# Stacked attention and feed-forward layers over 32 batches in fp32

A Trainium2 kernel in raw Bass, and a series of changes to it. Each change is traced through the code, then its result is given.

Each attention layer runs as a software pipeline over steps -4 to 32, in which the tensor, scalar, vector and gpsimd engines each work on several batches in one step. Scores have PSUM banks of their own, while projections, transposed probabilities, weighted values and the output projection share a ring of four banks filled in the sequence given by `order`, with `ending` for step 31 of a wide layer. The `filled` and `emptied` semaphores count fills and copies per emptying engine, so every engine must follow the ring's sequence. Other semaphores, such as `exp_ready`, `inverted`, `divided` and `shifted`, order the softmax: the scalar engine takes exponentials, the vector engine maxima and reciprocals, and in wide layers gpsimd divides the probabilities in place. The feed-forward layer pipelines groups of two batches in the same way.

## The inputs

The reference program's inputs, by name, type and shape:

~~~text
x: float32 [32, 128, 128]
ctx_768: float32 [32, 128, 96]
L0_xattn_ln1_g: float32 [128]
L0_xattn_ln1_b: float32 [128]
L0_xattn_Wq1: float32 [128, 1024]
L0_xattn_Wk1: float32 [128, 1024]
L0_xattn_Wv1: float32 [128, 1024]
L0_xattn_Wo1: float32 [1024, 128]
L0_xattn_bo1: float32 [128]
L0_xattn_ln2_g: float32 [128]
L0_xattn_ln2_b: float32 [128]
L0_xattn_Wq2: float32 [128, 1024]
L0_xattn_Wk2: float32 [96, 1024]
L0_xattn_Wv2: float32 [96, 1024]
L0_xattn_Wo2: float32 [1024, 128]
L0_xattn_bo2: float32 [128]
L0_xattn_ln3_g: float32 [128]
L0_xattn_ln3_b: float32 [128]
L0_xattn_Wp: float32 [128, 1024]
L0_xattn_bp: float32 [1024]
L0_xattn_Wf2: float32 [512, 128]
L0_xattn_bf2: float32 [128]
L1_xattn_Wq: float32 [128, 128]
L1_xattn_bq: float32 [128]
L1_xattn_Wk: float32 [96, 128]
L1_xattn_bk: float32 [128]
L1_xattn_Wv: float32 [96, 128]
L1_xattn_bv: float32 [128]
L1_xattn_Wo: float32 [128, 128]
L1_xattn_bo: float32 [128]
L1_xattn_ln_g: float32 [128]
L1_xattn_ln_b: float32 [128]
L1_xattn_W1: float32 [128, 512]
L1_xattn_b1: float32 [512]
L1_xattn_W2: float32 [512, 128]
L1_xattn_b2: float32 [128]
L2_xattn_Wq: float32 [128, 1024]
L2_xattn_Wk: float32 [96, 1024]
L2_xattn_Wv: float32 [96, 1024]
L2_xattn_Wo: float32 [1024, 128]
L2_xattn_bo: float32 [128]
L2_xattn_gamma: float32 [128]
L2_xattn_beta: float32 [128]
L3_xattn_Wq: float32 [128, 128]
L3_xattn_Wk: float32 [128, 96]
L3_xattn_Wv: float32 [128, 96]
L3_xattn_Wo: float32 [128, 128]
L3_xattn_bo: float32 [128]
~~~

## The kernel

This version passes the check below. Parts that the changes do not touch are left out, as marked.

~~~python
from contextlib import ExitStack
import concourse.bass as bass
from concourse import mybir
FP32 = mybir.dt.float32
ALU = mybir.AluOpType
ACT = mybir.ActivationFunctionType
AX = mybir.AxisListType
BATCHES, TOKENS, DIM = 32, 128, 128
CTX = 96
HEADS = 16
WIDE = 64
NARROW = DIM // HEADS
INNER = HEADS * WIDE
EPS = 1e-5
FF_HIDDEN = 4 * DIM
BANK = 512
SLOT_HEADS = 8
class At:
    def __init__(self, n, i=None):
        self.n, self.i = n, i
    def plus(self, k):
        return At(self.n + k, self.i)
# ... lines 23 to 27 left out
    def index(self):
        return self.times(1)
class Ring:
    BANKS = 4
    def __init__(self, order, steps, batches, other_orders):
        self.batches = batches
        self.nth, self.fill, self.at_fill = {}, {}, []
# ... lines 35 to 49 left out
    def bank(self, name, at):
        return self.fill[name, at.n] % self.BANKS
    def before(self, name, at):
# ... lines 53 to 56 left out
        return engine, (base if at.i is None else at.i * self.per_step[engine] + base)
def pipeline(engine, step, first, last, steady_first, steady_last, before_loop=lambda: None):
    count = (steady_last - steady_first + 1) // 2 * 2
    for t in range(first, steady_first):
# ... lines 61 to 66 left out
    for t in range(steady_first + count, last + 1):
        step(At(t))
def build(nc, a, out):
    ctx = ExitStack()
    with ctx:
        def sb(name, shape):
            return ctx.enter_context(nc.sbuf_tensor(name, shape, FP32))
        def sem(name):
            return ctx.enter_context(nc.semaphore(name))
# ... lines 76 to 79 left out
        W = {}
# ... lines 81 to 114 left out
        def column(v):
            return v.rearrange("(p a) -> p a", a=1)
# ... lines 117 to 129 left out
            def _(sp):
                load(sp, "x_early", x[:, 0:early, :], x_dram[:, 0:early, :])
                load_norm(sp, "L0a_in", "ln1", "L0_xattn_ln1_g", "L0_xattn_ln1_b")
                for w in ("q", "k"):
                    load(sp, "L0a_in", W["L0a", w][:, :], a[f"L0_xattn_W{w}1"])
            @block.gpsimd
            def _(pool):
                nc.gpsimd.memset(ident[:, :], 0.0).then_inc(consts_ready, 1)
                pool.wait_ge(consts_ready, 1)
                nc.gpsimd.affine_select(out=ident[:, :], in_=ident[:, :], compare_op=ALU.not_equal, fill=1.0,
                                        base=0, pattern=[[-1, 128]], channel_multiplier=1).then_inc(consts_ready, 1)
                nc.gpsimd.memset(minus_half[:, :], -0.5).then_inc(consts_ready, 1)
                nc.gpsimd.memset(eps[:, :], EPS).then_inc(consts_ready, 1)
                pool.wait_ge(consts_ready, 4)
# ... lines 144 to 176 left out
        with nc.sbuf_tensor("ctx_rows", [TOKENS, BATCHES, CTX], FP32) as ctx_rows:
# ... lines 178 to 183 left out
            with ExitStack() as work:
                banks = work.enter_context(nc.psum_tensor("setup_banks", [128, 8, BANK], FP32))
                block = work.enter_context(nc.Block())
                @block.gpsimd
                def _(pool):
                    nc.gpsimd.memset(ctxT[ones_row:ones_row + 1, :, :], 1.0).then_inc(mask_ready, 1)
                    pool.wait_ge(mask_ready, 1)
                    nc.gpsimd.memset(head_mask[:, :], 1.0).then_inc(mask_ready, 1)
                    steps = 2
                    for lo in (0, 64):
                        for base, sign in ((0, 1), (NARROW - 1, -1)):
                            pool.wait_ge(mask_ready, steps)
                            part = head_mask[lo:lo + 64, :]
                            nc.gpsimd.affine_select(out=part, in_=part, compare_op=ALU.is_ge, fill=0.0, base=base,
                                                    pattern=[[-NARROW * sign, SLOT_HEADS]],
                                                    channel_multiplier=sign).then_inc(mask_ready, 1)
                            steps += 1
                    pool.wait_ge(mask_ready, steps)
                @block.tensor
                def _(pe):
                    pe.wait_ge(loaded["ctx"], 16)
                    for n in range(BATCHES // 4):
                        if n >= 4:
                            pe.wait_ge(ctx_bank_copied, n - 3)
                        for k in range(4):
                            last = nc.tensor.transpose(banks[0:CTX, 4 + n % 4, 128 * k:128 * k + 128],
                                                       ctx_rows[:, 4 * n + k, :], ident[:, :])
                        last.then_inc(ctx_bank_full, 1)
                    pe.wait_ge(loaded["L3"], 16 * 5)
                    for n, (w, cols) in enumerate((("q", DIM), ("k", CTX), ("v", CTX), ("o", DIM))):
                        nc.tensor.transpose(banks[0:cols, n, 0:DIM], W["L3", w][:, 0:cols],
                                            ident[:, :]).then_inc(w3_bank_full, 1)
# ... lines 216 to 219 left out
                def _(dve):
                    for n in range(0, BATCHES // 4, 2):
                        dve.wait_ge(ctx_bank_full, n + 1)
                        if n:
                            dve.wait_ge(ctx_bank_copied, n)
                        nc.vector.tensor_copy(*copy_ctx(n)).then_inc(ctx_bank_copied, 1)
                    for n, (w, rows) in enumerate((("q", DIM), ("k", CTX), ("v", CTX), ("o", DIM))):
                        dve.wait_ge(w3_bank_full, n + 1)
                        nc.vector.tensor_copy(W["L3", w + "T"][0:rows, :], banks[0:rows, n, 0:DIM])
                @block.scalar
                def _(act):
                    for n in range(1, BATCHES // 4, 2):
                        act.wait_ge(ctx_bank_full, n + 1)
                        act.wait_ge(ctx_bank_copied, n)
                        nc.scalar.activation(*copy_ctx(n), ACT.Copy).then_inc(ctx_bank_copied, 1)
# ... lines 235 to 239 left out
        with nc.sbuf_tensor("y", [TOKENS, BATCHES, DIM], FP32) as y:
            attention(nc, "L1", x, y, ctxT, W["L1", "q"], W["L1", "k"], W["L1", "v"], W["L1", "o"],
                      ident, minus_half, eps, bias["L1"], None, head=NARROW, kv_rows=CTX + 1, scale=NARROW ** -0.5,
                      waits=[(loaded["L1"], loads["L1"])], q_bias=bq, head_mask=head_mask)
            feed_forward(nc, "L1ff", x, y, w1, w2, b1, bias["L1ff"], norm["L1_ln"], ident, minus_half, eps, gated=False,
                         waits=[(loaded["L1"], loads["L1"])])
        attention(nc, "L2", x, x, ctxT, W["L2", "q"], W["L2", "k"], W["L2", "v"], W["L2", "o"],
                  ident, minus_half, eps, bias["L2"], norm["L2_ln"], head=WIDE, kv_rows=CTX, scale=1.0,
                  out_scale=WIDE ** -0.5, waits=[(loaded["L2"], loads["L2"])])
        attention(nc, "L3", x, x, ctxT, W["L3", "qT"], W["L3", "kT"], W["L3", "vT"], W["L3", "oT"],
                  ident, minus_half, eps, bias["L3"], None, head=NARROW, kv_rows=CTX, scale=NARROW ** -0.5,
                  waits=[(loaded["L3"], loads["L3"])], head_mask=head_mask, store=(out_dram, stored))
def attention(nc, layer, x, dst, ctxT, wq, wk, wv, wo, ident, minus_half, eps, bias_o, norm, *, head, kv_rows,
              scale, waits, q_bias=None, head_mask=None, out_scale=1.0, late_weights=None, late_x=None,
              sync_program=None, store=None):
    wide = head == WIDE
    residual = dst is x
    self_attention = ctxT is None
    if wide:
        order = [("Wo", -1, "dve"), ("T0", 0, "act"), ("T1", 0, "act"), ("q0", 2, "act"), ("k0", 2, "act"),
                 ("PV0", 0, "dve"), ("T2", 0, "act"), ("T3", 0, "act"), ("q1", 2, "act"), ("k1", 2, "act"),
                 ("v0", 1, "act"), ("v1", 1, "act"), ("hT", 3, "dve"), ("PV1", 0, "dve")]
    else:
        order = [("PV0", -1, "dve"), ("hT", 3, "dve"), ("qk", 2, "act"), ("T0", 0, "act"), ("T1", 0, "act"),
                 ("Wo", -1, "dve"), ("T2", 0, "act"), ("T3", 0, "act"), ("v0", 1, "act"), ("iT", 0, "act")]
    first, last = -4, BATCHES
    steady_first, steady_last = 3, BATCHES - 5
    ending = [("Wo", -1, "dve")] + [(f"T{n}", 0, "act") for n in range(4)] + [("PV0", 0, "dve"), ("PV1", 0, "dve")]
    ring = Ring(order, range(first, last + 1), BATCHES, {BATCHES - 1: ending} if wide else {})
    chunks = INNER // 128
    half_rows = 64
    last_v = "v1" if wide else "v0"
    PROBS_0 = 1 if wide else 2
    GROUP = 4
    QUAD = DIM // 4
    SKEW = QUAD + NARROW
    def here(at, lag):
        return 0 <= at.n + lag < BATCHES
    with ExitStack() as ctx:
        def sb(name, shape):
            return ctx.enter_context(nc.sbuf_tensor(f"{layer}_{name}", shape, FP32))
        def sem(name):
            return ctx.enter_context(nc.semaphore(f"{layer}_{name}"))
        rows_h = sb("rows_h", [TOKENS, DIM])
        hT = sb("hT", [DIM, 2, TOKENS])
        cT = None if self_attention else sb("cT", [kv_rows, 2, TOKENS])
        if wide:
            qT = sb("qT", [128, 2, chunks, TOKENS])
            kT = sb("kT", [128, 2, chunks, TOKENS])
            v = sb("v", [TOKENS, 2, INNER])
            oT = sb("oT", [128, chunks, TOKENS])
        else:
# ... lines 292 to 311 left out
        scores = ctx.enter_context(nc.psum_tensor(f"{layer}_scores", [TOKENS, 2, 2, GROUP, TOKENS], FP32))
        ring_banks = ctx.enter_context(nc.psum_tensor(f"{layer}_ring", [128, Ring.BANKS, BANK], FP32))
        filled = {"act": sem("ring_filled_act"), "dve": sem("ring_filled_dve")}
        emptied = {"act": sem("ring_emptied_act"), "dve": sem("ring_emptied_dve")}
        if norm is not None:
            stats_ready, moments_ready = sem("stats_ready"), sem("moments_ready")
            var_ready, rstd_ready = sem("var_ready"), sem("rstd_ready")
        rows_h_ready = sem("rows_h_ready")
        if not self_attention:
            cT_ready = sem("cT_ready")
        if residual:
# ... lines 323 to 329 left out
        inverted = [sem("inverted_0"), sem("inverted_1")]
        if wide:
            divided = sem("divided")
        else:
# ... lines 334 to 339 left out
        def bank(name, at):
            return ring_banks[:, ring.bank(name, at), :]
        def await_filled(engine, name, at):
            engine.wait_ge(filled[ring.engine[name]], ring.count(name, at))
        def await_emptied(engine, name, at):
            engine.wait_ge(emptied[ring.engine[name]], ring.count(name, at))
        def steps(engine, step):
            def before_loop():
                if late_x:
                    engine.wait_ge(*late_x)
            pipeline(engine, step, first, last, steady_first, steady_last, before_loop)
        if sync_program is not None:
            block.sync(sync_program)
        @block.tensor
        def _(pe):
# ... lines 355 to 361 left out
            def filled_by(instruction, name):
                instruction.then_inc(filled[ring.engine[name]], 1)
            def score(at, s):
                p = at.n % 2
                if wide:
                    await_emptied(pe, f"q{s}", at)
                    await_emptied(pe, f"k{s}", at)
                else:
                    pe.wait_ge(keys_apart, at.times(1, 1))
                if at.n >= 1 and s == 1:
                    pe.wait_ge(shifted, at.times(1, 0))
                for i in range(GROUP if wide else 1):
                    for r in range(2):
                        if at.n >= 1 and s == 0 and i == 0:
                            pe.wait_ge(exp_ready[0], at.times(2, r - 1))
                        part = slice(half_rows * r, half_rows * (r + 1))
                        if wide:
                            c = GROUP * s + i
                            to, q, k = scores[:, s, r, i, :], qT[part, p, c, :], kT[part, p, c, :]
                        else:
                            to, q = scores[:, s, r, :, :], qT[part, p, :]
                            k = k_apart[part, p, GROUP * s:GROUP * (s + 1), :]
                        last = nc.tensor.matmul(to, q, k, start=True, stop=True, tile_position=(half_rows * r, 0))
                last.then_inc(scores_full[s], 1)
            def transpose_probs(at, n):
                s, r = divmod(n, 2)
                if r == 0:
                    if wide:
                        pe.wait_ge(divided, at.times(2, s + 1))
                    else:
                        pe.wait_ge(exp_ready[s], at.times(2, 2) if s == 0 else at.times(1, 1))
                to = start_fill(f"T{n}", at)
                for i in range(GROUP):
                    last = nc.tensor.transpose(to[:, TOKENS * i:TOKENS * (i + 1)], slot_probs(at, s)[:, GROUP * r + i, :],
                                               ident[:, :])
                filled_by(last, f"T{n}")
# ... lines 398 to 404 left out
            def await_kv_source(at):
                if not self_attention:
                    pe.wait_ge(cT_ready, at.times(1, 1))
            def kv_source(at):
                return (hT if self_attention else cT)[0:kv_rows, at.n % 2, :]
            def queries_keys(at, n):
                if n == 0:
                    await_emptied(pe, "hT", at)
                    await_kv_source(at)
                if wide:
                    project_T(f"q{n}", at, wq, hT[:, at.n % 2, :], DIM, n)
                    project_T(f"k{n}", at, wk, kv_source(at), kv_rows, n)
                else:
                    to = start_fill("qk", at)
                    nc.tensor.matmul(to[:, 0:TOKENS], wq[:, :], hT[:, at.n % 2, :], start=True, stop=True)
                    filled_by(nc.tensor.matmul(to[:, TOKENS:2 * TOKENS], wk[0:kv_rows, :], kv_source(at),
                                               start=True, stop=True), "qk")
            def values(at, n):
                if late_weights and at.n == 0 and n == 0:
                    pe.wait_ge(*late_weights)
                to = start_fill(f"v{n}", at)
                cols = BANK if wide else DIM
                filled_by(nc.tensor.matmul(to[:, 0:cols], kv_source(at), wv[0:kv_rows, cols * n:cols * (n + 1)],
                                           start=True, stop=True), f"v{n}")
            def weigh_wide(at, s):
                if s == 0:
                    await_emptied(pe, last_v, at)
                await_emptied(pe, f"T{2 * s + 1}", at)
                to = start_fill(f"PV{s}", at)
                for i in range(GROUP):
                    for r in range(2):
                        h = 2 * (GROUP * s + i) + r
                        last = nc.tensor.matmul(to[WIDE * r:WIDE * (r + 1), TOKENS * i:TOKENS * (i + 1)],
                                                v[:, at.n % 2, WIDE * h:WIDE * (h + 1)],
                                                probsT[:, SLOT_HEADS * s + GROUP * r + i, :],
                                                start=True, stop=True, tile_position=(0, WIDE * r))
                filled_by(last, f"PV{s}")
            def weigh_narrow(at):
                await_emptied(pe, last_v, at)
                await_emptied(pe, "T3", at)
                to = start_fill("PV0", at)
                for j in range(4):
                    for g in range(4):
                        r, s = divmod(g, 2)
                        last = nc.tensor.matmul(to[QUAD * g:QUAD * (g + 1), 0:TOKENS],
                                                v[:, at.n % 2, g, QUAD * j:QUAD * (j + 1)],
                                                probsT[:, SLOT_HEADS * s + GROUP * r + j, :],
                                                start=j == 0, stop=j == 3, tile_position=(0, QUAD * g))
                filled_by(last, "PV0")
            def transpose_inverses(at):
                pe.wait_ge(inv_wide_ready, at.times(1, 1))
                filled_by(nc.tensor.transpose(start_fill("iT", at)[:, 0:TOKENS],
                                              inv_wide[:, at.n % 2, :, :].rearrange("p h d -> p (h d)"),
                                              ident[:, :]), "iT")
            def transpose_h(at):
                pe.wait_ge(rows_h_ready, at.times(1, 1))
                filled_by(nc.tensor.transpose(start_fill("hT", at)[:, 0:TOKENS], rows_h[:, :], ident[:, :]), "hT")
            def project_out(at):
                await_emptied(pe, "PV0", at)
                to = start_fill("Wo", at)
                pieces = chunks if wide else 1
                for c in range(pieces):
                    if c == GROUP:
                        await_emptied(pe, "PV1", at)
                    w = wo[:, c, :] if wide else wo[:, :]
                    last = nc.tensor.matmul(to[:, 0:DIM], oT[:, c, :], w, start=c == 0, stop=c == pieces - 1)
                filled_by(last, "Wo")
            def wide_step(t):
                ending = not here(t, 2)
                if here(t, 1):
                    score(t.plus(1), 0)
                if here(t, -1):
                    project_out(t.plus(-1))
                if here(t, 0):
                    transpose_probs(t, 0)
                    transpose_probs(t, 1)
                if here(t, 2):
                    queries_keys(t.plus(2), 0)
                if ending and here(t, 1):
                    score(t.plus(1), 1)
                if here(t, 0) and here(t, 1):
                    weigh_wide(t, 0)
                if not ending and here(t, 1):
                    score(t.plus(1), 1)
                if here(t, 0):
                    transpose_probs(t, 2)
                    transpose_probs(t, 3)
                if here(t, 2):
                    queries_keys(t.plus(2), 1)
                if here(t, 1):
                    values(t.plus(1), 0)
                    values(t.plus(1), 1)
                if here(t, 3):
                    transpose_h(t.plus(3))
                if here(t, 0) and not here(t, 1):
                    weigh_wide(t, 0)
                if here(t, 0):
                    weigh_wide(t, 1)
            def narrow_step(t):
                if here(t, 1) and here(t, 0):
                    score(t.plus(1), 0)
                if here(t, -1):
                    weigh_narrow(t.plus(-1))
                if here(t, 3):
                    transpose_h(t.plus(3))
                if here(t, 2):
                    queries_keys(t.plus(2), 0)
                if here(t, 1) and not here(t, 0):
                    score(t.plus(1), 0)
                if here(t, 0):
                    transpose_probs(t, 0)
                    transpose_probs(t, 1)
                if here(t, -1):
                    project_out(t.plus(-1))
                if here(t, 1):
                    score(t.plus(1), 1)
                if here(t, 0):
                    transpose_probs(t, 2)
                    transpose_probs(t, 3)
                if here(t, 1):
                    values(t.plus(1), 0)
                if here(t, 0):
                    transpose_inverses(t)
            steps(pe, wide_step if wide else narrow_step)
        @block.scalar
        def _(act):
            nc.scalar.activation(table_loader[:, :], eps[:, :], ACT.Exp)
            def copied(to, src):
                nc.scalar.activation(to, src, ACT.Copy).then_inc(emptied["act"], 1)
            def exponentiate_0(at, r):
                if r == 0:
                    act.wait_ge(neg_max_ready, at.times(1, 1))
                    if at.n >= 1:
                        act.wait_ge(inverted[0], at.times(1, 0))
                for i in range(GROUP):
                    n = GROUP * r + i
                    done = nc.scalar.activation(slot_probs(at, 0)[:, n, :], scores[:, 0, r, i, :], ACT.Exp, scale=scale,
                                                bias=neg_max[:, n:n + 1], accum_out=sums[:, r, 0, i:i + 1])
                done.then_inc(exp_ready[0], 1)
            def exponentiate_1(at):
                act.wait_ge(shifted, at.times(1, 1))
                nc.scalar.activation(slot_probs(at, 1), slot_probs(at, 1), ACT.Exp, scale=scale).then_inc(exp_ready[1], 1)
            def projections(at, n):
                p = at.n % 2
                if wide:
                    for name, to in ((f"q{n}", qT), (f"k{n}", kT)):
                        await_filled(act, name, at)
                        copied(to[:, p, 4 * n:4 * n + 4, :].rearrange("p c t -> p (c t)"), bank(name, at))
                else:
                    await_filled(act, "qk", at)
                    if at.n >= 2:
                        act.wait_ge(keys_apart, at.times(1, -1))
                    src = bank("qk", at)
                    if q_bias is None:
                        nc.scalar.activation(qT[:, p, :], src[:, 0:TOKENS], ACT.Copy)
                    else:
                        nc.scalar.activation(qT[:, p, :], src[:, 0:TOKENS], ACT.Identity, bias=q_bias[:, :])
                    copied(kT[:, p, :], src[:, TOKENS:2 * TOKENS])
            def values(at):
                if wide:
                    for n in range(2):
                        await_filled(act, f"v{n}", at)
                        copied(v[:, at.n % 2, BANK * n:BANK * (n + 1)], bank(f"v{n}", at))
                else:
                    if at.n == 0:
                        act.wait_ge(v_cleared, 1)
                    await_filled(act, "v0", at)
                    copied(v[:, at.n % 2, :, :].rearrange("p g (j k) -> p g j k", k=SKEW)[:, :, :, 0:NARROW],
                           bank("v0", at)[:, 0:DIM].rearrange("p (g j d) -> p g j d", j=4, d=NARROW))
            def turned_probs(at, n):
                await_filled(act, f"T{n}", at)
                copied(probsT[:, GROUP * n:GROUP * (n + 1), :].rearrange("p h t -> p (h t)"), bank(f"T{n}", at))
            def step(t):
                if wide:
                    if here(t, 0):
                        turned_probs(t, 0)
                        turned_probs(t, 1)
                    if here(t, 2):
                        projections(t.plus(2), 0)
                    if here(t, 1):
                        exponentiate_0(t.plus(1), 0)
                    if here(t, 0):
                        turned_probs(t, 2)
                        turned_probs(t, 3)
                    if here(t, 1):
                        exponentiate_0(t.plus(1), 1)
                    if here(t, 2):
                        projections(t.plus(2), 1)
                else:
                    if here(t, 2):
                        projections(t.plus(2), 0)
                    if here(t, 1):
                        exponentiate_0(t.plus(1), 0)
                    if here(t, 0):
                        turned_probs(t, 0)
                        turned_probs(t, 1)
                    if here(t, 1):
                        exponentiate_0(t.plus(1), 1)
                    if here(t, 0):
                        turned_probs(t, 2)
                        turned_probs(t, 3)
                if here(t, 1):
                    values(t.plus(1))
                if not wide and here(t, 0):
                    await_filled(act, "iT", t)
                    copied(invT[:, :], bank("iT", t)[:, 0:TOKENS])
                if here(t, 1):
                    exponentiate_1(t.plus(1))
            steps(act, step)
        @block.vector
        def _(dve):
            for semaphore, value in waits:
                dve.wait_ge(semaphore, value)
            def statistics(at):
                p = at.n % 2
                nc.vector.bn_stats(stats[:, p, :], x[:, at.index, :]).then_inc(stats_ready, 1)
                dve.wait_ge(stats_ready, at.times(1, 1))
                nc.vector.memset(wait_carrier[:, :], 0.0)
                nc.vector.bn_aggr(moments[:, p, :], stats[:, p, :]).then_inc(moments_ready, 1)
            def normalise(at):
                p = at.n % 2
                dve.wait_ge(moments_ready, at.times(1, 1))
                dve.wait_ge(rstd_ready, at.times(1, 1))
                if at.n >= 1:
                    await_filled(dve, "hT", at.plus(-1))
                nc.vector.tensor_scalar(rows_h[:, :], x[:, at.index, :], moments[:, p, 0:1], rstd[:, p, :],
                                        ALU.subtract, ALU.mult).then_inc(rows_h_ready, 1)
            def slot(s):
                return scores[:, s, :, :, :].rearrange("p r i k -> p (r i) k")
            def row_maxima(at, s):
                dve.wait_ge(scores_full[s], at.times(1, 1))
                nc.vector.tensor_reduce(row_max[:, s, :], slot(s), AX.X, ALU.max).then_inc(max_ready[s], 1)
                dve.wait_ge(max_ready[s], at.times(1, 1))
            def negate_maxima(at):
                if at.n >= 1:
                    dve.wait_ge(exp_ready[0], at.times(2, 0))
                nc.vector.tensor_scalar(neg_max[:, :], row_max[:, 0, :], -scale, None,
                                        ALU.mult).then_inc(neg_max_ready, 1)
# ... lines 643 to 648 left out
            def add_up(at):
                dve.wait_ge(exp_ready[1], at.times(1, 1))
                nc.vector.tensor_reduce(sums[:, :, 1, :], slot_probs(at, 1).rearrange("p (r i) k -> p r i k", r=2),
                                        AX.X, ALU.add).then_inc(sum_ready, 1)
            def invert(at, s):
                if s == 0:
                    dve.wait_ge(exp_ready[0], at.times(2, 2))
                else:
                    dve.wait_ge(sum_ready, at.times(1, 1))
                if wide and at.n >= 1:
                    dve.wait_ge(divided, at.times(2, s - 1))
                nc.vector.reciprocal(inv_sum[:, :, s, :], sums[:, :, s, :]).then_inc(inverted[s], 1)
            def repeat_inverses(at):
                dve.wait_ge(inverted[1], at.times(1, 1))
                nc.vector.tensor_copy(inv_wide[:, at.n % 2, :, :],
                                      inv_sum[:, :, :, :].rearrange("p r s i -> p (r s i)").unsqueeze(2)
                                      .to_broadcast([TOKENS, HEADS, NARROW])).then_inc(inv_wide_ready, 1)
            def weighted_wide(at, s):
                await_filled(dve, f"PV{s}", at)
                nc.vector.tensor_copy(oT[:, GROUP * s:GROUP * (s + 1), :].rearrange("p c t -> p (c t)"),
                                      bank(f"PV{s}", at)).then_inc(emptied["dve"], 1)
            def weighted_narrow(at):
                await_emptied(dve, "iT", at)
                await_filled(dve, "PV0", at)
                nc.vector.tensor_tensor(oT[:, 0, :], bank("PV0", at)[:, 0:TOKENS], invT[:, :],
                                        ALU.mult).then_inc(emptied["dve"], 1)
            def turned_h(at):
                await_filled(dve, "hT", at)
                src = bank("hT", at)[:, 0:TOKENS]
                if norm is None:
                    nc.vector.tensor_copy(hT[:, at.n % 2, :], src).then_inc(emptied["dve"], 1)
                else:
                    nc.vector.tensor_scalar(hT[:, at.n % 2, :], src, norm[0][:, :], norm[1][:, :],
                                            ALU.mult, ALU.add).then_inc(emptied["dve"], 1)
            def finish(at):
                await_filled(dve, "Wo", at)
                if residual:
                    dve.wait_ge(x_bias_ready, at.times(1, 1))
                    plus = x_bias[:, at.n % 2, :]
                else:
                    plus = bias_o[:, :]
                src = bank("Wo", at)[:, 0:DIM]
                if out_scale == 1.0:
                    done = nc.vector.tensor_tensor(dst[:, at.index, :], src, plus, ALU.add)
                else:
                    done = nc.vector.scalar_tensor_tensor(dst[:, at.index, :], src, out_scale, plus,
                                                          ALU.mult, ALU.add)
                done.then_inc(emptied["dve"], 1)
            def wide_step(t):
                if here(t, 1):
                    row_maxima(t.plus(1), 0)
                    negate_maxima(t.plus(1))
                if here(t, -1):
                    finish(t.plus(-1))
                if here(t, 0):
                    add_up(t)
                    invert(t, 1)
                if here(t, 4):
                    statistics(t.plus(4))
                if here(t, 2) and here(t, 0):
                    weighted_wide(t, 0)
                if here(t, 3):
                    normalise(t.plus(3))
                if here(t, 1):
                    row_maxima(t.plus(1), 1)
                    subtract_maxima(t.plus(1))
                if not here(t, 2) and here(t, 0):
                    weighted_wide(t, 0)
                if here(t, 3):
                    turned_h(t.plus(3))
                if here(t, 0):
                    weighted_wide(t, 1)
                if here(t, 1):
                    invert(t.plus(1), 0)
            def narrow_step(t):
                if here(t, 1):
                    row_maxima(t.plus(1), 0)
                    negate_maxima(t.plus(1))
                if here(t, -1):
                    weighted_narrow(t.plus(-1))
                if here(t, 3):
                    turned_h(t.plus(3))
                if t.n == -2:
                    nc.vector.memset(v[:, :, :, :], 0.0).then_inc(v_cleared, 1)
                if here(t, 0):
                    add_up(t)
                    invert(t, 1)
                    repeat_inverses(t)
                if here(t, -1):
                    finish(t.plus(-1))
                if here(t, 1):
                    row_maxima(t.plus(1), 1)
                    subtract_maxima(t.plus(1))
                    invert(t.plus(1), 0)
            steps(dve, wide_step if wide else narrow_step)
        @block.gpsimd
        def _(pool):
# ... lines 746 to 760 left out
            def add_bias(at):
                if late_weights and at.n == 0:
                    pool.wait_ge(*late_weights)
                if at.n >= 2:
                    await_emptied(pool, "Wo", at.plus(-2))
                nc.gpsimd.tensor_tensor(x_bias[:, at.n % 2, :], x[:, at.index, :], bias_o[:, :],
                                        ALU.add).then_inc(x_bias_ready, 1)
# ... lines 768 to 779 left out
            def divide(at, s):
                pool.wait_ge(inverted[s], at.times(1, 1))
                to = slot_probs(at, s).rearrange("p (r i) k -> p r i k", r=2)
                nc.gpsimd.tensor_tensor(to, to, inv_sum[:, :, s, :].unsqueeze(3)
                                        .to_broadcast([TOKENS, 2, GROUP, TOKENS]), ALU.mult).then_inc(divided, 1)
            def step(t):
                if wide and here(t, 0):
                    divide(t, 1)
                if norm is not None and here(t, 4):
                    inverse_deviation(t.plus(4))
                if norm is None and here(t, 3):
                    copy_rows(t.plus(3))
                if not wide and here(t, 2):
                    set_keys_apart(t.plus(2))
                if residual and here(t, 1):
                    add_bias(t.plus(1))
                if not self_attention and here(t, 3):
                    stage_context(t.plus(3))
                if wide and here(t, 1):
                    divide(t.plus(1), 0)
            steps(pool, step)
        if store is not None:
            @block.sync
            def _(sp):
                out_dram, stored = store
                for b in range(BATCHES):
                    await_emptied(sp, "Wo", At(b))
                    sp.dma_start(out_dram[:, b, :], dst[:, b, :]).then_inc(stored, 16)
                sp.wait_ge(stored, 16 * BATCHES)
def feed_forward(nc, layer, x, src, w_in, w_out, b_in, bias_out, norm, ident, minus_half, eps, *, gated, waits):
    SIZE = 2
    GROUPS = BATCHES // SIZE
    CHUNKS = FF_HIDDEN // 128
    add_src = src is not x
    def here(at, lag):
        return 0 <= at.n + lag < GROUPS
    with ExitStack() as ctx:
        def sb(name, shape):
            return ctx.enter_context(nc.sbuf_tensor(f"{layer}_{name}", shape, FP32))
        def sem(name):
            return ctx.enter_context(nc.semaphore(f"{layer}_{name}"))
# ... lines 821 to 831 left out
        in_banks = ctx.enter_context(nc.psum_tensor(f"{layer}_in", [128, 4, BANK], FP32))
        out_banks = ctx.enter_context(nc.psum_tensor(f"{layer}_out", [128, 2, BANK], FP32))
        turn_banks = ctx.enter_context(nc.psum_tensor(f"{layer}_turn", [128, 2, BANK], FP32))
# ... lines 835 to 850 left out
        block = ctx.enter_context(nc.Block())
        def steps(engine, step):
            pipeline(engine, step, -3, GROUPS - 1, 2, GROUPS - 4)
        def gate_bank(c):
            return in_banks[:, c % 2 if gated else c, 0:SIZE * TOKENS]
        def value_bank(c):
            return in_banks[:, 2 + c % 2, 0:SIZE * TOKENS]
        @block.tensor
        def _(pe):
# ... lines 860 to 886 left out
            def contract(at):
# ... lines 888 to 895 left out
                last.then_inc(out_full, 1)
            def step(t):
                if here(t, 1):
                    expand(t.plus(1))
                if here(t, 2):
                    transpose_rows(t.plus(2))
                if here(t, 0):
                    contract(t)
            steps(pe, step)
        @block.scalar
        def _(act):
            nc.scalar.activation(table_loader[:, :], eps[:, :], ACT.Gelu)
            for semaphore, value in waits:
                act.wait_ge(semaphore, value)
            def activate(at):
                for c in range(CHUNKS):
                    act.wait_ge(gate_full, at.times(CHUNKS, c + 1))
                    if gated:
                        if at.n > 0 or c >= 2:
                            act.wait_ge(hidden_ready, at.times(CHUNKS, c - 1))
                        nc.scalar.activation(gelu[:, c % 2, :], gate_bank(c), ACT.Gelu,
                                             bias=b_in[:, CHUNKS + c:CHUNKS + c + 1]).then_inc(gelu_ready, 1)
                    else:
                        if at.n >= 2:
                            act.wait_ge(out_full, at.times(1, -1))
                        nc.scalar.activation(hidden[:, at.n % 2, c, :], gate_bank(c), ACT.Gelu,
                                             bias=b_in[:, c:c + 1]).then_inc(hidden_ready, 1)
            def step(t):
                if here(t, 1):
                    activate(t.plus(1))
            steps(act, step)
        @block.vector
        def _(dve):
            for semaphore, value in waits:
                dve.wait_ge(semaphore, value)
            def statistics(at):
                for k in range(SIZE):
                    if k == 0 and at.n >= 1:
                        dve.wait_ge(rstd_ready, at.times(1, 0))
                    nc.vector.bn_stats(stats[:, k, :], src[:, at.times(SIZE, k), :]).then_inc(stats_ready, 1)
                for k in range(SIZE):
                    if k == 0:
                        dve.wait_ge(stats_ready, at.times(SIZE, SIZE))
                        nc.vector.memset(wait_carrier[:, :], 0.0)
                    nc.vector.bn_aggr(moments[:, k, :], stats[:, k, :]).then_inc(moments_ready, 1)
            def normalise(at):
                dve.wait_ge(moments_ready, at.times(SIZE, SIZE))
                dve.wait_ge(rstd_ready, at.times(1, 1))
                if at.n >= 1:
                    dve.wait_ge(turned, at.times(1, 0))
                for k in range(SIZE):
                    nc.vector.tensor_scalar(rows_h[:, k, :], src[:, at.times(SIZE, k), :], moments[:, k, 0:1],
                                            rstd[:, k:k + 1], ALU.subtract, ALU.mult).then_inc(rows_ready, 1)
            def scale_turned(at):
                dve.wait_ge(turned, at.times(1, 1))
                nc.vector.tensor_scalar(hT[:, at.n % 2, :], turn_banks[:, at.n % 2, 0:SIZE * TOKENS], norm[0][:, :], norm[1][:, :],
                                        ALU.mult, ALU.add).then_inc(hT_ready, 1)
            def gate(at):
                for c in range(CHUNKS):
                    dve.wait_ge(value_full, at.times(CHUNKS, c + 1))
                    dve.wait_ge(gelu_ready, at.times(CHUNKS, c + 1))
                    nc.vector.scalar_tensor_tensor(hidden[:, at.n % 2, c, :], value_bank(c),
                                                   b_in[:, c:c + 1], gelu[:, c % 2, :], ALU.add,
                                                   ALU.mult).then_inc(hidden_ready, 1)
            def finish(at):
                dve.wait_ge(out_full, at.times(1, 1))
                dve.wait_ge(base_ready, at.times(SIZE, SIZE))
                nc.vector.tensor_tensor(x[:, bass.ds(at.times(SIZE), SIZE), :],
                                        out_banks[:, at.n % 2, 0:SIZE * DIM].rearrange("p (k d) -> p k d", k=SIZE),
                                        base[:, at.n % 2, :, :], ALU.add).then_inc(out_added, 1)
            def step(t):
                if here(t, 2):
                    normalise(t.plus(2))
                if gated and here(t, 1):
                    gate(t.plus(1))
                if here(t, 2):
                    scale_turned(t.plus(2))
                if here(t, 3):
                    statistics(t.plus(3))
                if here(t, 0):
                    finish(t)
            steps(dve, step)
        @block.gpsimd
        def _(pool):
# ... lines 980 to 990 left out
            def residual(at):
                if at.n >= 2:
                    pool.wait_ge(out_added, at.times(1, -1))
                for k in range(SIZE):
# ... lines 995 to 1000 left out
                    else:
                        nc.gpsimd.tensor_tensor(row, x[:, at.times(SIZE, k), :], bias_out[:, :],
                                                ALU.add).then_inc(base_ready, 1)
            def step(t):
                if here(t, 3):
                    inverse_deviation(t.plus(3))
                if here(t, 1):
                    residual(t.plus(1))
            steps(pool, step)
def kernel(**inputs):
# ... lines 1011 to 1016 left out
    for name in inputs:
        value = _np.ascontiguousarray(inputs[name])
        arrays[f"in_{name}"] = value
        aps[name] = nc.dram_tensor(f"in_{name}", value.shape, _mybir.dt.from_np(value.dtype),
                                   kind="ExternalInput").ap()
    result = nc.dram_tensor("out_x", (BATCHES, TOKENS, DIM), _mybir.dt.float32, kind="ExternalOutput").ap()
# ... lines 1023 to 1026 left out
~~~

## The check

Each version is built for the chip and then run in the instruction-level simulator with its race detector on. The run must end, and the outputs must be finite and agree with the reference within bounds. A version can fail by a data race (a PSUM bank conflict among them), a semaphore race, a deadlock, NaN or inf, wrong values, a read of memory that it has not written, or a refusal by the build. The simulator fills memory that was never written with NaN and refuses most reads of bytes that still belong to an earlier tile.

## Change 1, to the kernel above

~~~diff
--- before.py
+++ after.py
@@ -264,7 +264,7 @@
                  ("Wo", -1, "dve"), ("T2", 0, "act"), ("T3", 0, "act"), ("v0", 1, "act"), ("iT", 0, "act")]
     first, last = -4, BATCHES
     steady_first, steady_last = 3, BATCHES - 5
-    ending = [("Wo", -1, "dve")] + [(f"T{n}", 0, "act") for n in range(4)] + [("PV0", 0, "dve"), ("PV1", 0, "dve")]
+    ending = order[1:3] + order[0:1] + order[3:]
     ring = Ring(order, range(first, last + 1), BATCHES, {BATCHES - 1: ending} if wide else {})
     chunks = INNER // 128
     half_rows = 64
@@ -470,21 +470,23 @@
                     last = nc.tensor.matmul(to[:, 0:DIM], oT[:, c, :], w, start=c == 0, stop=c == pieces - 1)
                 filled_by(last, "Wo")
             def wide_step(t):
-                ending = not here(t, 2)
+                before_last = here(t, 1) and not here(t, 2)
                 if here(t, 1):
                     score(t.plus(1), 0)
-                if here(t, -1):
+                if before_last:
+                    score(t.plus(1), 1)
+                if here(t, -1) and here(t, 1):
                     project_out(t.plus(-1))
                 if here(t, 0):
                     transpose_probs(t, 0)
                     transpose_probs(t, 1)
+                if here(t, -1) and not here(t, 1):
+                    project_out(t.plus(-1))
                 if here(t, 2):
                     queries_keys(t.plus(2), 0)
-                if ending and here(t, 1):
-                    score(t.plus(1), 1)
-                if here(t, 0) and here(t, 1):
+                if here(t, 0):
                     weigh_wide(t, 0)
-                if not ending and here(t, 1):
+                if here(t, 1) and not before_last:
                     score(t.plus(1), 1)
                 if here(t, 0):
                     transpose_probs(t, 2)
@@ -496,8 +498,6 @@
                     values(t.plus(1), 1)
                 if here(t, 3):
                     transpose_h(t.plus(3))
-                if here(t, 0) and not here(t, 1):
-                    weigh_wide(t, 0)
                 if here(t, 0):
                     weigh_wide(t, 1)
             def narrow_step(t):
@@ -574,43 +574,51 @@
             def turned_probs(at, n):
                 await_filled(act, f"T{n}", at)
                 copied(probsT[:, GROUP * n:GROUP * (n + 1), :].rearrange("p h t -> p (h t)"), bank(f"T{n}", at))
-            def step(t):
-                if wide:
-                    if here(t, 0):
-                        turned_probs(t, 0)
-                        turned_probs(t, 1)
-                    if here(t, 2):
-                        projections(t.plus(2), 0)
-                    if here(t, 1):
-                        exponentiate_0(t.plus(1), 0)
-                    if here(t, 0):
-                        turned_probs(t, 2)
-                        turned_probs(t, 3)
-                    if here(t, 1):
-                        exponentiate_0(t.plus(1), 1)
-                    if here(t, 2):
-                        projections(t.plus(2), 1)
-                else:
-                    if here(t, 2):
-                        projections(t.plus(2), 0)
-                    if here(t, 1):
-                        exponentiate_0(t.plus(1), 0)
-                    if here(t, 0):
-                        turned_probs(t, 0)
-                        turned_probs(t, 1)
-                    if here(t, 1):
-                        exponentiate_0(t.plus(1), 1)
-                    if here(t, 0):
-                        turned_probs(t, 2)
-                        turned_probs(t, 3)
+            def wide_step(t):
+                before_last = here(t, 1) and not here(t, 2)
+                if here(t, 0):
+                    turned_probs(t, 0)
+                    turned_probs(t, 1)
+                if here(t, 2):
+                    projections(t.plus(2), 0)
+                if here(t, 1):
+                    exponentiate_0(t.plus(1), 0)
+                if before_last:
+                    exponentiate_0(t.plus(1), 1)
+                if here(t, 0):
+                    turned_probs(t, 2)
+                    turned_probs(t, 3)
+                if here(t, 1) and not before_last:
+                    exponentiate_0(t.plus(1), 1)
+                if here(t, 2):
+                    projections(t.plus(2), 1)
+                if before_last:
+                    exponentiate_1(t.plus(1))
                 if here(t, 1):
                     values(t.plus(1))
-                if not wide and here(t, 0):
+                if here(t, 1) and not before_last:
+                    exponentiate_1(t.plus(1))
+            def narrow_step(t):
+                if here(t, 2):
+                    projections(t.plus(2), 0)
+                if here(t, 1):
+                    exponentiate_0(t.plus(1), 0)
+                if here(t, 0):
+                    turned_probs(t, 0)
+                    turned_probs(t, 1)
+                if here(t, 1):
+                    exponentiate_0(t.plus(1), 1)
+                if here(t, 0):
+                    turned_probs(t, 2)
+                    turned_probs(t, 3)
+                if here(t, 1):
+                    values(t.plus(1))
+                if here(t, 0):
                     await_filled(act, "iT", t)
                     copied(invT[:, :], bank("iT", t)[:, 0:TOKENS])
                 if here(t, 1):
                     exponentiate_1(t.plus(1))
-            steps(act, step)
+            steps(act, wide_step if wide else narrow_step)
         @block.vector
         def _(dve):
             for semaphore, value in waits:
@@ -695,17 +703,22 @@
                                                           ALU.mult, ALU.add)
                 done.then_inc(emptied["dve"], 1)
             def wide_step(t):
+                before_last = here(t, 1) and not here(t, 2)
                 if here(t, 1):
                     row_maxima(t.plus(1), 0)
                     negate_maxima(t.plus(1))
-                if here(t, -1):
+                if here(t, -1) and here(t, 1):
                     finish(t.plus(-1))
                 if here(t, 0):
                     add_up(t)
                     invert(t, 1)
+                if here(t, -1) and not here(t, 1):
+                    finish(t.plus(-1))
                 if here(t, 4):
                     statistics(t.plus(4))
-                if here(t, 2) and here(t, 0):
+                if before_last:
+                    row_maxima(t.plus(1), 1)
+                if here(t, 0):
                     weighted_wide(t, 0)
                 if here(t, 3):
                     normalise(t.plus(3))
~~~

The change gives the wide layer's last two steps their own order on the tensor, scalar and vector engines, moves `Wo` behind `T0` and `T1` in `ending`, and splits the scalar `step` in two. Two things are to be checked: whether `exponentiate_1` ahead of `values` can get `shifted` without deadlock, and whether `row_maxima` and `weighted_wide` advance `max_ready[1]` and `emptied["dve"]` exactly as the waits count.

In step 30 the scalar engine issues `T0`, `T1`, both halves of `exponentiate_0`, `T2`, `T3`, `exponentiate_1`, then `values`. It awaits `shifted` 32, from `subtract_maxima(t.plus(1))`. The vector calls ahead of that need `score(t.plus(1), 1)`, second on the tensor queue, and `PV0` of batch 30, whose `weigh_wide` waits for `T1` and for `v1` of batch 30, copied in step 29. None needs batch 31's `v0` or `v1`, so no circle forms.

The new `row_maxima(t.plus(1), 1)` under `if before_last:` joins the kept one under `if here(t, 1):`. The first raises `max_ready[1]` to 32. The second rewrites `row_max[:, 1, :]`, and its `dve.wait_ge(max_ready[s], at.times(1, 1))` asks for 32, which already stands. `subtract_maxima` consumes these maxima next. The Trainium skill's VectorE page says issue order does not protect a same-engine read-after-write, so that read races with the second reduction.

`weighted_wide(t, 0)` is doubled too, adding `emptied["dve"]` increments, but its repeat is issued after `subtract_maxima`.

Verdict: it fails with a data race.

Result: the version failed with a data race.

~~~text
RaceCondition: Single-core race (core 0)
READ(L0a_row_max) without proper synchronization with prior op WRITE(L0a_row_max) which is DVE instruction #472, but this READ is only synchronized with DVE instructions through #470.
Prior Instruction I-2077 : DVE TensorReduce wait:S[L0a_scores_full_1]>=32 out=[dt.float32@L0a_row_max_set+8:[[16, 128], [1, 8]]] in=[dt.float32@L0a_scores_set+1024:[[2048, 128], [128, 8], [1, 128]]] op=AluOpType.max axis=AxisListType.X  update:S[L0a_max_ready_1]++1
Current Instruction I-2080 : DVE TensorTensor wait:S[L0a_ring_filled_act]>=314 out=[dt.float32@L0a_probs_set+1024:[[2048, 128], [1, 1024]]] in=[dt.float32@L0a_scores_set+1024:[[2048, 128], [1, 1024]], dt.float32@L0a_row_max_set+8:[[16, 128], [1, 8], [0, 128]]] op=AluOpType.subtract  update:S[L0a_shifted]++1
~~~

## Change 2, to the kernel above

~~~diff
--- before.py
+++ after.py
@@ -264,7 +264,7 @@
                  ("Wo", -1, "dve"), ("T2", 0, "act"), ("T3", 0, "act"), ("v0", 1, "act"), ("iT", 0, "act")]
     first, last = -4, BATCHES
     steady_first, steady_last = 3, BATCHES - 5
-    ending = [("Wo", -1, "dve")] + [(f"T{n}", 0, "act") for n in range(4)] + [("PV0", 0, "dve"), ("PV1", 0, "dve")]
+    ending = order[1:3] + order[0:1] + order[3:]
     ring = Ring(order, range(first, last + 1), BATCHES, {BATCHES - 1: ending} if wide else {})
     chunks = INNER // 128
     half_rows = 64
@@ -470,21 +470,23 @@
                     last = nc.tensor.matmul(to[:, 0:DIM], oT[:, c, :], w, start=c == 0, stop=c == pieces - 1)
                 filled_by(last, "Wo")
             def wide_step(t):
-                ending = not here(t, 2)
+                before_last = here(t, 1) and not here(t, 2)
                 if here(t, 1):
                     score(t.plus(1), 0)
-                if here(t, -1):
+                if before_last:
+                    score(t.plus(1), 1)
+                if here(t, -1) and here(t, 1):
                     project_out(t.plus(-1))
                 if here(t, 0):
                     transpose_probs(t, 0)
                     transpose_probs(t, 1)
+                if here(t, -1) and not here(t, 1):
+                    project_out(t.plus(-1))
                 if here(t, 2):
                     queries_keys(t.plus(2), 0)
-                if ending and here(t, 1):
-                    score(t.plus(1), 1)
-                if here(t, 0) and here(t, 1):
+                if here(t, 0):
                     weigh_wide(t, 0)
-                if not ending and here(t, 1):
+                if here(t, 1) and not before_last:
                     score(t.plus(1), 1)
                 if here(t, 0):
                     transpose_probs(t, 2)
@@ -496,8 +498,6 @@
                     values(t.plus(1), 1)
                 if here(t, 3):
                     transpose_h(t.plus(3))
-                if here(t, 0) and not here(t, 1):
-                    weigh_wide(t, 0)
                 if here(t, 0):
                     weigh_wide(t, 1)
             def narrow_step(t):
@@ -695,30 +695,36 @@
                                                           ALU.mult, ALU.add)
                 done.then_inc(emptied["dve"], 1)
             def wide_step(t):
+                before_last = here(t, 1) and not here(t, 2)
                 if here(t, 1):
                     row_maxima(t.plus(1), 0)
                     negate_maxima(t.plus(1))
-                if here(t, -1):
+                if here(t, -1) and here(t, 1):
                     finish(t.plus(-1))
                 if here(t, 0):
                     add_up(t)
                     invert(t, 1)
+                if here(t, -1) and not here(t, 1):
+                    finish(t.plus(-1))
                 if here(t, 4):
                     statistics(t.plus(4))
-                if here(t, 2) and here(t, 0):
+                if before_last:
+                    row_maxima(t.plus(1), 1)
+                if here(t, 0):
                     weighted_wide(t, 0)
                 if here(t, 3):
                     normalise(t.plus(3))
-                if here(t, 1):
+                if here(t, 1) and not before_last:
                     row_maxima(t.plus(1), 1)
+                if before_last:
+                    invert(t.plus(1), 0)
+                if here(t, 1):
                     subtract_maxima(t.plus(1))
-                if not here(t, 2) and here(t, 0):
-                    weighted_wide(t, 0)
                 if here(t, 3):
                     turned_h(t.plus(3))
                 if here(t, 0):
                     weighted_wide(t, 1)
-                if here(t, 1):
+                if here(t, 1) and not before_last:
                     invert(t.plus(1), 0)
             def narrow_step(t):
                 if here(t, 1):
~~~

The change reorders the wide layer's last two steps on the tensor and vector engines, with a matching `ending`, and leaves the scalar engine's order alone. Two things are to be checked: whether `invert(t.plus(1), 0)` ahead of `subtract_maxima` gets its `exp_ready[0]` count without a circular wait, and whether the fills and `emptied["dve"]` increments of `Wo`, `PV0` and `PV1` follow the ring's order.

For batch 31, `invert(t.plus(1), 0)` waits for `exp_ready[0]` 64 and `divided` 61. The latter is gpsimd's slot 0 division of batch 30, issued in step 29. The former comes from `exponentiate_0(t.plus(1), 1)`, behind the copies of `T0` to `T3` and ahead of `exponentiate_1`. On the tensor queue `T2` follows `weigh_wide(t, 0)`, which needs `T1` and batch 30's `v1`, and waits for `divided` 62, released by `invert(t, 1)`, already issued. The fills four before `T2` and `T3` are `Wo` and `T0`, emptied by earlier calls. None of this needs `shifted` 32, so there is no circle.

In step 30 the tensor engine fills `Wo`, `T0`, `T1`, `PV0`, `T2`, `T3`, `v0`, `v1`, `PV1`, as `order` gives them. In step 31 it fills `T0`, `T1`, `Wo`, `PV0`, `T2`, `T3`, `PV1`, as `ending` does. The vector engine calls `finish`, `weighted_wide(t, 0)`, `weighted_wide(t, 1)` once in each step, then `finish` in step 32. `emptied["dve"]` goes from 121 through 124 and 127 to 128, which is 4 × 32 fills.

Verdict: it passes the check.

Result: the version passed the check.

## Change 3, on top of change 2

~~~diff
--- before.py
+++ after.py
@@ -574,43 +574,51 @@
             def turned_probs(at, n):
                 await_filled(act, f"T{n}", at)
                 copied(probsT[:, GROUP * n:GROUP * (n + 1), :].rearrange("p h t -> p (h t)"), bank(f"T{n}", at))
-            def step(t):
-                if wide:
-                    if here(t, 0):
-                        turned_probs(t, 0)
-                        turned_probs(t, 1)
-                    if here(t, 2):
-                        projections(t.plus(2), 0)
-                    if here(t, 1):
-                        exponentiate_0(t.plus(1), 0)
-                    if here(t, 0):
-                        turned_probs(t, 2)
-                        turned_probs(t, 3)
-                    if here(t, 1):
-                        exponentiate_0(t.plus(1), 1)
-                    if here(t, 2):
-                        projections(t.plus(2), 1)
-                else:
-                    if here(t, 2):
-                        projections(t.plus(2), 0)
-                    if here(t, 1):
-                        exponentiate_0(t.plus(1), 0)
-                    if here(t, 0):
-                        turned_probs(t, 0)
-                        turned_probs(t, 1)
-                    if here(t, 1):
-                        exponentiate_0(t.plus(1), 1)
-                    if here(t, 0):
-                        turned_probs(t, 2)
-                        turned_probs(t, 3)
+            def wide_step(t):
+                before_last = here(t, 1) and not here(t, 2)
+                if here(t, 0):
+                    turned_probs(t, 0)
+                    turned_probs(t, 1)
+                if here(t, 2):
+                    projections(t.plus(2), 0)
+                if here(t, 1):
+                    exponentiate_0(t.plus(1), 0)
+                if before_last:
+                    exponentiate_0(t.plus(1), 1)
+                if here(t, 0):
+                    turned_probs(t, 2)
+                    turned_probs(t, 3)
+                if here(t, 1) and not before_last:
+                    exponentiate_0(t.plus(1), 1)
+                if here(t, 2):
+                    projections(t.plus(2), 1)
+                if before_last:
+                    exponentiate_1(t.plus(1))
                 if here(t, 1):
                     values(t.plus(1))
-                if not wide and here(t, 0):
+                if here(t, 1) and not before_last:
+                    exponentiate_1(t.plus(1))
+            def narrow_step(t):
+                if here(t, 2):
+                    projections(t.plus(2), 0)
+                if here(t, 1):
+                    exponentiate_0(t.plus(1), 0)
+                if here(t, 0):
+                    turned_probs(t, 0)
+                    turned_probs(t, 1)
+                if here(t, 1):
+                    exponentiate_0(t.plus(1), 1)
+                if here(t, 0):
+                    turned_probs(t, 2)
+                    turned_probs(t, 3)
+                if here(t, 1):
+                    values(t.plus(1))
+                if here(t, 0):
                     await_filled(act, "iT", t)
                     copied(invT[:, :], bank("iT", t)[:, 0:TOKENS])
                 if here(t, 1):
                     exponentiate_1(t.plus(1))
-            steps(act, step)
+            steps(act, wide_step if wide else narrow_step)
         @block.vector
         def _(dve):
             for semaphore, value in waits:
~~~

The change splits the scalar `step` into wide and narrow versions and, in the wide step before the last, issues `exponentiate_0(t.plus(1), 1)` before `T2` and `T3` are copied and `exponentiate_1` before `values`. Two things are to be checked: whether `exponentiate_0` writes its half of `slot_probs` only after `T1`'s transposes have read it, and whether `shifted` arrives without needing the `v0` and `v1` copies.

`PROBS_0 = 1 if wide else 2` gives the wide layer one copy of slot 0. In step 30, `T0` reads entries 0 to 3 of batch 30's slot 0 and `T1` entries 4 to 7, after `divided` 61. Each fill's increment sits on its last transpose, and the Trainium skill's TensorE page says matmuls complete in program order. `turned_probs(t, 0)` and `turned_probs(t, 1)` await both fills before either `exponentiate_0` call, so division and reads are over when entries 0 to 7 are rewritten. The old `sums` are safe too: the call with r = 0 waits for `inverted[0]` 31.

`exponentiate_1` waits for `shifted` 32, from `subtract_maxima(t.plus(1))`. Ahead of that, the vector engine needs `scores_full[1]` 32, `PV0` of batch 30 and `exp_ready[0]` 64. `PV0` needs `T1` copied and `v1` of batch 30, copied in step 29; both exponential halves are already issued. The tensor engine issues `T2` and `T3` before `values(t.plus(1), 0)`, so transposing slot 1 needs no batch 31 value. The copies still run `T0` to `T3`, `v0`, `v1`, the ring's sequence.

Verdict: it passes the check.

Result: the version passed the check.

## Change 4, on top of change 3

~~~diff
--- before.py
+++ after.py
@@ -576,15 +576,15 @@
                 copied(probsT[:, GROUP * n:GROUP * (n + 1), :].rearrange("p h t -> p (h t)"), bank(f"T{n}", at))
             def wide_step(t):
                 before_last = here(t, 1) and not here(t, 2)
+                if before_last:
+                    exponentiate_0(t.plus(1), 0)
                 if here(t, 0):
                     turned_probs(t, 0)
                     turned_probs(t, 1)
                 if here(t, 2):
                     projections(t.plus(2), 0)
                 if here(t, 1):
-                    exponentiate_0(t.plus(1), 0)
-                if before_last:
-                    exponentiate_0(t.plus(1), 1)
+                    exponentiate_0(t.plus(1), 1 if before_last else 0)
                 if here(t, 0):
                     turned_probs(t, 2)
                     turned_probs(t, 3)
~~~

The change moves `exponentiate_0(t.plus(1), 0)` ahead of the `T0` and `T1` copies in the scalar engine's wide step before the last, leaving `exponentiate_0(t.plus(1), 1)` after them. Two things are to be checked: whether the first half of `slot_probs(t, 0)` is no longer needed by `divide` or `T0` when it is written, and whether `neg_max_ready` arrives without those copies.

With `PROBS_0 = 1 if wide else 2`, batches 30 and 31 share slot 0's bytes. In step 30 the first half of batch 30's slot 0 has two users left. Gpsimd's `divide`, the last call of its step 29, starts at `inverted[0]` 31, multiplies all eight heads in place and raises `divided` to 61. `T0` then waits for 61 and reads entries 0 to 3. In the version it starts from, `turned_probs(t, 0)` awaited that fill before the exponentials. The moved call, now first in the scalar step, waits for `neg_max_ready` 32 and `inverted[0]` 31, and the latter only shows that the division may begin.

`neg_max_ready` 32 needs `row_maxima(t.plus(1), 0)`, hence `score(t.plus(1), 0)`, plus `exp_ready[0]` 62 from batch 30. These stand at the heads of the vector and tensor steps and need no `T0` or `T1` copy, so the call does not hang. Nor does this path carry the division: the tensor engine's latest `divided` wait before that score is 60, for `T2` of batch 29. Entries 0 to 3 are therefore overwritten while gpsimd can still be writing them.

Verdict: it fails with a data race.

Result: the version failed with a data race.

~~~text
RaceCondition: Single-core race (core 0)
WRITE(L0a_probs) without proper synchronization with prior op WRITE(L0a_probs) which is Pool instruction #166, but this WRITE is only synchronized with Pool instructions through #164.
Prior Instruction I-2240 :  PL TensorTensor wait:S[L0a_inverted_0]>=31 out=[dt.float32@L0a_probs_set:[[2048, 128], [1, 1024]]] in=[dt.float32@L0a_probs_set:[[2048, 128], [1, 1024]], dt.float32@L0a_inv_sum_set:[[16, 128], [8, 2], [1, 4], [0, 128]]] op=AluOpType.mult  update:S[L0a_divided]++1
Current Instruction I-1623 : ACT Activation wait:S[L0a_inverted_0]>=31 out=[dt.float32@L0a_probs_set:[[2048, 128], [1, 128]], dt.float32@L0a_sums_set:[[16, 128], [1, 1]]] in=[dt.float32@L0a_scores_set:[[2048, 128], [1, 128]], dt.float32@L0a_neg_max_set:[[8, 128], [1, 1]], 0.125, 0] func=ActivationFunctionType.Exp 
~~~
